# A change to a kernel

A Trainium2 kernel in raw Bass. Each change is traced through the code before it is run; then its result is given, and at the end why.

## The inputs

From the reference program:

~~~python
kernel_name = 'mk_flamingo_gated_d2_seqx_r8_337f64'
~~~

The reference program's inputs, by name, type and shape:

~~~text
x: float32 [16, 64, 512]
ctx_4096: float32 [16, 64, 512]
mask_BxSxS2_ff0: float32 [16, 64, 64]
g_xattn: float32 [2]
g_ffn: float32 [2]
L0_xattn_Wq: float32 [64, 64]
L0_xattn_bq: float32 [64]
L0_xattn_Wk: float32 [64, 64]
L0_xattn_bk: float32 [64]
L0_xattn_Wv: float32 [64, 64]
L0_xattn_bv: float32 [64]
L0_ffn_weight: float32 [512, 512]
L0_ffn_bias: float32 [512]
L0_ffn_centroids: float32 [64, 512]
L0_ffn_assignments: int32 [512]
L1_xattn_wq: float32 [512, 4096]
L1_xattn_wk: float32 [512, 1024]
L1_xattn_wv: float32 [512, 1024]
L1_xattn_wo: float32 [4096, 512]
L1_ffn_w_gate: float32 [256, 512]
L1_ffn_s_wgate: float32 [256]
L1_ffn_w_up: float32 [256, 512]
L1_ffn_s_wup: float32 [256]
L1_ffn_w_down: float32 [512, 256]
L1_ffn_s_wdown: float32 [512]
L1_ffn_inv_gate: float32 [512]
L1_ffn_inv_up: float32 [512]
L1_ffn_inv_inter: float32 [256]
~~~

## The kernel

This version passes the check below. Parts that the changes do not touch are left out, as marked.

~~~python
from contextlib import ExitStack
import numpy as np
import concourse.bass as bass
from concourse import mybir
F32 = mybir.dt.float32
F32R = mybir.dt.float32r
BF16 = mybir.dt.bfloat16
I32 = mybir.dt.int32
ALU = mybir.AluOpType
ACT = mybir.ActivationFunctionType
AX = mybir.AxisListType
P = 128
B, S, D = 16, 64, 512
TOKENS = B * S
TILES = TOKENS // P
KC = D // P
LN_EPS = 1e-5
CLUSTERS = 64
W = CLUSTERS + D
# ... lines 20 to 27 left out
def row_sums(nc, dve, c, t, s_sum, s_mv, n):
    nc.vector.bn_stats(c["bn6"][:, t, :], c["x_sb"][:, t, :]).then_inc(s_sum, 1)
    dve.wait_ge(s_sum, n + 1)
    nc.vector.bn_aggr(c["mv"][:, t, :], c["bn6"][:, t, :]).then_inc(s_mv, 1)
def variance_eps(nc, c, s_var, a=0, b=TILES):
    nc.vector.tensor_scalar(c["veps"][:, a:b], c["mv"][:, a:b, 1], LN_EPS, None, ALU.add).then_inc(s_var, 1)
def inverse_deviation(nc, pool, c, s_var, s_rstd, a=0, b=TILES, n=1):
    pool.wait_ge(s_var, n)
    nc.gpsimd.tensor_tensor(c["rstd"][:, a:b, 0], c["veps"][:, a:b], c["mhalf"][:, a:b], ALU.pow)\
      .then_inc(s_rstd, 1)
def channel_attention(nc, d, c):
    x_sb, ident, tg = c["x_sb"], c["ident"], c["tg"]
# ... lines 40 to 45 left out
    with ExitStack() as ctx:
# ... lines 47 to 50 left out
        def sem(name):
            return ctx.enter_context(nc.semaphore(name))
# ... lines 53 to 55 left out
        w_v = sb("w_v", [P, P])
        b_qk = sb("b_qk", [P, 2])
        bv = sb("bv", [P, 2, S])
        xn = sb("xn0", [P, D])
        ctx_two = sb("ctx_two", [P, 2, D])
        ctx_stk = sb("ctx_stk", [P, 2, D], F32R)
        q_stk = sb("q_stk", [P, 2, D], F32R)
        k_hi = sb("k_hi", [P, 2, D], F32R)
        k_lo = sb("k_lo", [P, 2, D], F32R)
        v_sb = sb("v_sb", [P, KC, P])
        prob = sb("prob", [P, 4, D])
        nmax = sb("nmax0", [P, 8])
        zsum = sb("zsum0", [P, 8])
        rz = sb("rz0", [P, 8])
        p_t = sb("p_t", [P, 2, KC, D])
        QK = [bank("QK0"), bank("QK1")]
        RR = [bank("RR0"), bank("RR1"), bank("RR2")]
        TP = [c["PB2"][:, p, :] for p in range(2)]
        OB = c["ROW"]
        s_x = [sem(f"x{t}_loaded") for t in range(TILES)]
        s_wq, s_wv, s_par, s_ctx = sem("w_qk_loaded"), sem("w_v_loaded"), sem("params_loaded"), sem("ctx_loaded")
        s_zero = sem("weights_zeroed")
        s_tg = sem("gates_ready")
        s_sum, s_mv, s_var, s_rstd = sem("sums_ready"), sem("mean_var_ready"), sem("var_ready"), sem("rstd_ready")
        s_wqk, s_chi, s_clo = sem("w_qk_split"), sem("ctx_hi_ready"), sem("ctx_lo_ready")
        s_xn = sem("xn_ready")
        s_qk, qk_hi, qk_free = sem("qk_done"), sem("qk_hi_ready"), sem("qk_free")
        s_v, s_vsb = sem("v_done"), sem("v_ready")
        s_r = sem("r_done")
        s_max, s_exp, s_rz, s_p = sem("max_ready"), sem("exp_done"), sem("rz_ready"), sem("prob_ready")
        s_t, pt_act, pt_dve = sem("t_done"), sem("pt_by_act"), sem("pt_by_dve")
# ... lines 87 to 93 stand in the diff
        def _(sp):
            ctx_b = d["ctx"].rearrange("(t b p) n -> t p b n", b=2, p=S)
            def load_ctx(t):
                for h in range(2):
                    sp.dma_start(ctx_two[S * h:S * h + S, :, :], ctx_b[t, :, :, :]).then_inc(s_ctx, 16)
            load_ctx(0)
            sp.wait_ge(s_zero, 1)
            for b in range(2):
                rows = slice(S * b, S * b + S)
                sp.dma_start(w_v[rows, rows], d["WvT"]).then_inc(s_wv, 16)
            for t in range(TILES):
                sp.dma_start(x_sb[:, t, :], d["x"][P * t:P * t + P, :]).then_inc(s_x[t], 16)
            with sp.Fori(1, TILES) as t:
                sp.wait_ge(s_chi, 2 * t)
                sp.wait_ge(s_clo, 2 * t)
                load_ctx(t)
            sp.dma_start(c["bias0"][:, :], d["bias0"].partition_broadcast(P)).then_inc(c["s_small"], 16)
            sp.dma_start(c["assign_i"][:, :], d["assign"].partition_broadcast(CLUSTERS)).then_inc(c["s_small"], 16)
            sp.dma_start(c["cluster_id"][:, :], d["cluster_ids"]).then_inc(c["s_small"], 16)
            load_ahead(sp, d, c)
        def outside(t):
            return isinstance(t, int) and not 0 <= t < TILES
        def later(t):
            return not (isinstance(t, int) and t == 0)
        @block.scalar
        def _(act):
            act.dma_start(w_qk[:, :, :], d["WqkT"]).then_inc(s_wq, 16)
            act.dma_start(b_qk[:, :], d["b_qk"]).then_inc(s_wq, 16)
            act.dma_start(ident[:, :], d["ident"]).then_inc(s_par, 16)
            for b in range(2):
                act.dma_start(bv[:, b, :], d["bv"].partition_broadcast(P)).then_inc(s_par, 16)
            act.dma_start(tg[:, :], d["gates"].partition_broadcast(P)).then_inc(s_tg, 16)
            def ctx_round(t, b):
                if outside(t):
                    return
                act.wait_ge(s_ctx, 32 * t + 32)
                if later(t):
                    act.wait_ge(s_qk, 4 * t + 2 * b - 2)
                nc.scalar.activation(ctx_stk[:, b, :], ctx_two[:, b, :], ACT.Copy).then_inc(s_chi, 1)
            def qk_round(t, n):
                if outside(t):
                    return
                act.wait_ge(s_qk, 4 * t + n + 1)
                if later(t):
                    act.wait_ge(s_r, 8 * t - 4 + 4 * (n // 2))
                dst, is_k = (k_hi, 1) if n % 2 else (q_stk, 0)
                nc.scalar.activation(dst[:, n // 2, :], QK[n % 2][:, :], ACT.Identity,
                                     bias=b_qk[:, is_k:is_k + 1]).then_inc(qk_hi, 1)
            def exponentials(t, u):
                if outside(t):
                    return
                act.wait_ge(s_max, 8 * t + u + 1)
                if later(t) or u >= 4:
                    act.wait_ge(s_t, 8 * t + u - 3)
                nc.scalar.activation(prob[:, u % 4, :], RR[u % 3][:, :], ACT.Exp,
                                     bias=nmax[:, u:u + 1], accum_out=zsum[:, u:u + 1]).then_inc(s_exp, 1)
            def evacuate(t, u):
                if outside(t):
                    return
                act.wait_ge(s_t, 8 * t + u + 1)
# ... lines 154 to 160 stand in the diff
                    return
                act.wait_ge(s_raw, 16)
                nc.scalar.activation(ctx_hi[:, t, :], ctx_raw[:, t, :], ACT.Copy).then_inc(s_thi, 1)
            def weight_round(t):
                if isinstance(t, int) and not 1 <= t < TILES - 1:
                    return
                act.wait_ge(s_w, 16)
                nc.scalar.activation(w_hi[:, t - 1, :], w_raw[:, t - 1, :], ACT.Copy).then_inc(s_whi, 1)
            def step(i):
                qk_round(i, 3)
                ctx_round(i + 1, 1)
                exponentials(i, 1)
                qk_round(i + 1, 0)
                exponentials(i, 2)
                exponentials(i, 3)
                eighth_round(i)
                weight_round(i)
                exponentials(i, 4)
                evacuate(i, 0)
                exponentials(i, 5)
                qk_round(i + 1, 1)
                evacuate(i, 2)
                exponentials(i, 6)
                exponentials(i, 7)
                evacuate(i, 4)
                qk_round(i + 1, 2)
                ctx_round(i + 2, 0)
                exponentials(i + 1, 0)
                evacuate(i, 6)
            ctx_round(0, 0)
            act.wait_ge(s_wq, 32)
            nc.scalar.activation(w_qk_hi[:, :, :], w_qk[:, :, :], ACT.Copy).then_inc(s_wqk, 1)
            ctx_round(0, 1)
            qk_round(0, 0)
            qk_round(0, 1)
            act.dma_start(c["ctx_raw"][:, :, :], d["ctxT"].rearrange("(k p) n -> p k n", p=P)).then_inc(s_raw, 16)
            act.dma_start(c["w_raw"][:, :, :], d["w_cl"].rearrange("(k p) n -> p k n", p=P)).then_inc(s_w, 16)
            act.wait_ge(s_tg, 16)
            nc.scalar.activation(tg[:, :], tg[:, :], ACT.Tanh).then_inc(s_tg, 1)
            qk_round(0, 2)
            exponentials(0, 0)
            ctx_round(1, 0)
            qk_round(0, 3)
            exponentials(0, 1)
            ctx_round(1, 1)
            exponentials(0, 2)
            exponentials(0, 3)
            qk_round(1, 0)
            eighth_round(0)
            exponentials(0, 4)
            evacuate(0, 0)
            exponentials(0, 5)
            qk_round(1, 1)
            evacuate(0, 2)
            exponentials(0, 6)
            exponentials(0, 7)
            evacuate(0, 4)
            qk_round(1, 2)
            ctx_round(2, 0)
            exponentials(1, 0)
            evacuate(0, 6)
            with act.Fori(1, 6) as i:
# ... lines 223 to 228 stand in the diff
            nc.vector.memset(c["mhalf"][:, :], -0.5).then_inc(s_zero, 1)
# ... lines 230 to 237 stand in the diff
                                        ALU.subtract, ALU.mult).then_inc(s_xn, 1)
            def qk_rest(t, n):
                if outside(t):
                    return
                dve.wait_ge(qk_hi, 4 * t + n + 1)
                b, is_k = n // 2, n % 2
                if is_k:
                    nc.vector.scalar_tensor_tensor(out=k_lo[:, b, :], in0=QK[1][:, :],
                                                   scalar=b_qk[:, 1:2], in1=k_hi[:, b, :],
                                                   op0=ALU.add, op1=ALU.subtract).then_inc(qk_free, 1)
                else:
                    nc.vector.scalar_tensor_tensor(out=q_stk[S:P, b, :], in0=QK[0][S:P, :],
                                                   scalar=b_qk[S:P, 0:1], in1=q_stk[S:P, b, :],
                                                   op0=ALU.add, op1=ALU.subtract).then_inc(qk_free, 1)
            def value(t):
                if outside(t):
                    return
                dve.wait_ge(s_v, t + 1)
                if later(t):
                    dve.wait_ge(s_o, t)
                nc.vector.tensor_tensor(v_sb[:, :, :], OB[:, :].rearrange("p (j c) -> p j c", j=KC),
                                        bv[:, :, :].rearrange("p b c -> p (b c)").unsqueeze(1)
                                        .broadcast_to([P, KC, P]), ALU.add).then_inc(s_vsb, 1)
            def maximum(t, u):
                if outside(t):
                    return
                dve.wait_ge(s_r, 8 * t + u + 1)
                nc.vector.tensor_reduce(nmax[:, u:u + 1], RR[u % 3][:, :], AX.X, ALU.max,
                                        negate=True).then_inc(s_max, 1)
            def inverse(t, u):
                if outside(t):
                    return
                dve.wait_ge(s_exp, 8 * t + u + 1)
                nc.vector.reciprocal(rz[:, u:u + 1], zsum[:, u:u + 1]).then_inc(s_rz, 1)
            def evacuate(t, u):
                if outside(t):
                    return
                dve.wait_ge(s_t, 8 * t + u + 1)
                if later(t):
                    dve.wait_ge(s_o, t)
                nc.vector.tensor_copy(p_t[:, u // 4, :, (u % 4) * P:(u % 4 + 1) * P],
                                      TP[1][:, :].rearrange("p (j t) -> p j t", j=KC))\
                  .then_inc(pt_dve, 1)
            def update(t):
                if outside(t) or isinstance(t, int) and t == TILES - 1:
                    return
                dve.wait_ge(s_o, t + 1)
                nc.vector.scalar_tensor_tensor(out=x_sb[:, t, :], in0=OB[:, :], scalar=tg[:, 0:1],
                                               in1=x_sb[:, t, :], op0=ALU.mult, op1=ALU.add)\
                  .then_inc(s_upd, 1)
            def new_rows(t):
                if outside(t) or isinstance(t, int) and t == TILES - 1:
# ... lines 290 to 295 stand in the diff
            def step(i):
                inverse(i, 2)
                inverse(i, 3)
                update(i - 1)
                maximum(i, 4)
                new_rows(i - 1)
                maximum(i, 5)
                evacuate(i, 1)
                inverse(i, 4)
                maximum(i, 6)
                inverse(i, 5)
                maximum(i, 7)
                qk_rest(i + 1, 1)
                evacuate(i, 3)
                inverse(i, 6)
                normalize(i + 1)
                value(i)
                inverse(i, 7)
                evacuate(i, 5)
                maximum(i + 1, 0)
                qk_rest(i + 1, 2)
                evacuate(i, 7)
                maximum(i + 1, 1)
                inverse(i + 1, 0)
                maximum(i + 1, 2)
                qk_rest(i + 1, 3)
                maximum(i + 1, 3)
                inverse(i + 1, 1)
                qk_rest(i + 2, 0)
            dve.wait_ge(s_wqk, 1)
            nc.vector.tensor_tensor(w_qk_lo[:, :, :], w_qk[:, :, :], w_qk_hi[:, :, :], ALU.subtract)\
              .then_inc(s_wqk, 1)
            dve.wait_ge(s_wq, 32)
            for t in range(2):
                old_rows(t)
            dve.wait_ge(s_mv, 2)
            variance_eps(nc, c, s_var, 0, 2)
            qk_rest(0, 0)
# ... lines 334 to 357 stand in the diff
            inverse(0, 4)
            maximum(0, 6)
            inverse(0, 5)
            maximum(0, 7)
            qk_rest(1, 1)
            evacuate(0, 3)
            inverse(0, 6)
            normalize(1)
            dve.wait_ge(s_par, 48)
            value(0)
            inverse(0, 7)
            evacuate(0, 5)
            maximum(1, 0)
            qk_rest(1, 2)
            evacuate(0, 7)
            maximum(1, 1)
            inverse(1, 0)
            maximum(1, 2)
            qk_rest(1, 3)
            maximum(1, 3)
            inverse(1, 1)
            qk_rest(2, 0)
            inverse(1, 2)
            inverse(1, 3)
# ... lines 382 to 394 stand in the diff
            normalize(2)
            value(1)
            inverse(1, 7)
            evacuate(1, 5)
            maximum(2, 0)
            qk_rest(2, 2)
            evacuate(1, 7)
            maximum(2, 1)
            inverse(2, 0)
            maximum(2, 2)
            qk_rest(2, 3)
# ... lines 406 to 412 stand in the diff
            inverse(7, 2)
            inverse(7, 3)
            update(6)
            maximum(7, 4)
            maximum(7, 5)
            evacuate(7, 1)
            inverse(7, 4)
            maximum(7, 6)
            inverse(7, 5)
# ... lines 422 to 429 stand in the diff
            for t in range(TILES - 1):
# ... lines 431 to 437 stand in the diff
                nc.vector.tensor_scalar(c["ctx_raw"][:, t, 0:D], x_sb[:, t, :], mv[:, t, 0:1], rstd[:, t, :],
                                        ALU.subtract, ALU.mult).then_inc(s_lxn, 1)
        @block.gpsimd
        def _(pool):
            def ctx_rest(t, b):
                if outside(t):
                    return
                pool.wait_ge(s_chi, 2 * t + b + 1)
                nc.gpsimd.tensor_tensor(ctx_stk[S:P, b, :], ctx_two[S:P, b, :], ctx_stk[S:P, b, :],
                                        ALU.subtract).then_inc(s_clo, 1)
                pool.wait_ge(s_clo, 2 * t + b + 1)
            def waited(t, s, n):
                if not outside(t):
                    pool.wait_ge(s, n)
            def eighth_rest(t):
                if outside(t):
                    return
                pool.wait_ge(s_thi, t + 1)
                nc.gpsimd.tensor_tensor(ctx_lo[:, t, :], ctx_raw[:, t, :], ctx_hi[:, t, :],
                                        ALU.subtract).then_inc(s_tlo, 1)
            def weight_rest(t):
                if isinstance(t, int) and not 1 <= t < TILES - 1:
                    return
                pool.wait_ge(s_whi, t)
# ... lines 462 to 468 stand in the diff
                                        rz[:, u:u + 1].broadcast_to([P, D]), ALU.mult).then_inc(s_p, 1)
            def step(i):
                probabilities(i - 1, 4)
                weight_rest(i - 1)
                probabilities(i - 1, 5)
                probabilities(i - 1, 6)
                probabilities(i - 1, 7)
                waited((i - 1), s_p, 8 * (i - 1) + 8)
                ctx_rest(i + 1, 0)
                eighth_rest(i - 1)
                probabilities(i, 0)
                waited(i, s_p, 8 * i + 1)
                ctx_rest(i + 1, 1)
                probabilities(i, 1)
                probabilities(i, 2)
                probabilities(i, 3)
            ctx_rest(0, 0)
            ctx_rest(0, 1)
            pool.wait_ge(s_zero, 2)
            inverse_deviation(nc, pool, c, s_var, s_rstd, 0, 2)
            pool.wait_ge(s_rstd, 1)
            probabilities(0, 0)
            pool.wait_ge(s_p, 8 * 0 + 1)
            ctx_rest(1, 0)
            ctx_rest(1, 1)
# ... lines 494 to 500 stand in the diff
            probabilities(0, 7)
            pool.wait_ge(s_p, 8 * 0 + 8)
            ctx_rest(2, 0)
            eighth_rest(0)
            probabilities(1, 0)
            pool.wait_ge(s_p, 8 * 1 + 1)
            ctx_rest(2, 1)
# ... lines 508 to 514 stand in the diff
            inverse_deviation(nc, pool, c, s_var2, s_rstd2, 0, TILES - 1)
        @block.tensor
        def _(pe):
            def project(t, n):
                if outside(t):
                    return
                b, w = n // 2, n % 2
                pe.wait_ge(s_clo, 2 * t + b + 1)
                if later(t) or n >= 2:
                    pe.wait_ge(qk_free, 4 * t + n - 1)
                nc.tensor.matmul(QK[w][:, :], w_qk_lo[:, w, :], ctx_stk[:, b, :], start=True, stop=False)
                nc.tensor.matmul(QK[w][:, :], w_qk_hi[:, w, :], ctx_stk[:, b, :],
                                 start=False, stop=True).then_inc(s_qk, 1)
            def values(t):
                if outside(t):
                    return
                pe.wait_ge(s_xn, t + 1)
                if later(t):
                    pe.wait_ge(s_upd, t)
                else:
                    pe.wait_ge(s_wv, 32)
                for j in range(KC):
                    mm = nc.tensor.matmul(OB[:, j * P:(j + 1) * P], xn[:, j * P:(j + 1) * P], w_v[:, :],
                                          start=True, stop=True)
                mm.then_inc(s_v, 1)
            def scores(t, u):
                if outside(t):
                    return
                b, i = u // 4, u % 4
                if i == 0:
                    pe.wait_ge(qk_free, 4 * t + 2 * b + 2)
                if u >= 3:
                    pe.wait_ge(s_exp, 8 * t + u - 2)
                elif u < 2 and later(t):
                    pe.wait_ge(s_exp, 8 * t + u - 1)
                q = q_stk[:, b, i * P:(i + 1) * P]
                nc.tensor.matmul(RR[u % 3][:, :], q, k_hi[:, b, :], start=True, stop=False)
                nc.tensor.matmul(RR[u % 3][:, :], q, k_lo[:, b, :], start=False, stop=True).then_inc(s_r, 1)
# ... lines 553 to 559 stand in the diff
                    pe.wait_ge(s_par, 48)
                for j in range(KC):
                    mm = nc.tensor.transpose(TP[u % 2][:, j * P:(j + 1) * P],
                                             prob[:, u % 4, j * P:(j + 1) * P], ident[:, :])
                mm.then_inc(s_t, 1)
# ... lines 565 to 572 stand in the diff
                        rows = slice(S * b, S * b + S)
                        mm = nc.tensor.matmul(OB[rows, :], v_sb[:, j, rows], p_t[:, b, j, :],
                                              start=(j == 0), stop=(j == KC - 1))
                mm.then_inc(s_o, 1)
            def step(i):
                transposes(i - 1, 1)
                project(i, 1)
                scores(i - 1, 6)
                scores(i - 1, 7)
                project(i, 2)
                transposes(i - 1, 2)
                transposes(i - 1, 3)
                values(i - 1)
                transposes(i - 1, 4)
                transposes(i - 1, 5)
                scores(i, 0)
                scores(i, 1)
                scores(i, 2)
                transposes(i - 1, 6)
                transposes(i - 1, 7)
                project(i, 3)
                scores(i, 3)
                project(i + 1, 0)
                outputs(i - 1)
                scores(i, 4)
                scores(i, 5)
                transposes(i, 0)
            pe.wait_ge(s_wqk, 2)
            project(0, 0)
            project(0, 1)
            project(0, 2)
# ... lines 604 to 612 left out
            with pe.Fori(1, 7) as i:
                step(i)
            for i in range(7, 9):
                step(i)
# ... lines 617 to 624 left out
def clustered_linear(nc, d, c):
    x_sb, ident, tg = c["x_sb"], c["ident"], c["tg"]
# ... lines 627 to 632 left out
    with ExitStack() as ctx:
# ... lines 634 to 637 left out
        def sem(name):
            return ctx.enter_context(nc.semaphore(name))
        xn = c["ctx_raw"][:, :, 0:D]
# ... lines 641 to 646 left out
        rz = sb("rz1", [P, 2])
# ... lines 648 to 651 left out
        assign_f = sb("assign_f", [CLUSTERS, D])
        one_hot = sb("one_hot", [CLUSTERS, D])
        selected = sb("selected", [CLUSTERS, P])
        PB2 = c["PB2"]
        TP = [PB2[:, p, :] for p in range(2)]
# ... lines 657 to 661 left out
        s_max, s_maxt, s_exp, s_rz, s_hit = (sem("max_ready"), sem("max_scaled"), sem("exp_done"),
                                             sem("rz_ready"), sem("hits_ready"))
        s_row, s_gate, s_sum = sem("row_hit_ready"), sem("row_gate_ready"), sem("hit_sum_steps")
        s_rstd = sem("last_rstd_ready")
        s_upd, s_bn, s_mv, s_var = sem("last_x_updated"), sem("last_sums"), sem("last_mean_var"), sem("last_var_ready")
# ... lines 667 to 676 left out
        def _(act):
            def split(t, p):
                act.wait_ge(s_t, t + 1)
                nc.scalar.activation(xt_hi[:, p, :, :], TP[p][:, :].rearrange("p (k t) -> p k t", k=KC),
# ... lines 681 to 697 left out
            with act.Fori(1, TILES // 2 - 1) as i:
# ... lines 699 to 704 left out
        def _(dve):
            def normalize(t, p):
                nc.vector.tensor_scalar(xn[:, p, :], x_sb[:, t, :], mv[:, t, 0:1], rstd[:, t, :],
                                        ALU.subtract, ALU.mult).then_inc(s_xn, 1)
            def split(t, p):
                dve.wait_ge(s_hi, t + 1)
                nc.vector.tensor_tensor(xt_lo[:, p, :, :], TP[p][:, :].rearrange("p (k t) -> p k t", k=KC),
                                        xt_hi[:, p, :, :], ALU.subtract).then_inc(s_lo, 1)
            def maximum(t, p):
# ... lines 714 to 717 left out
                nc.vector.tensor_scalar(nmax_t[:, p:p + 1], nmax[:, p:p + 1], INV_TEMPERATURE, None,
                                        ALU.mult).then_inc(s_maxt, 1)
# ... lines 720 to 722 left out
            def bias_b(t, p):
                nc.vector.tensor_tensor(dense[:, t, DENSE_A:D], DB[p][:, 0:HALF],
                                        bias[:, DENSE_A:D], ALU.add).then_inc(s_dense, 1)
            def hit(t, p):
                dve.wait_ge(s_exp, t + 1)
                nc.vector.reciprocal(rz[:, p:p + 1], zsum[:, p:p + 1]).then_inc(s_rz, 1)
                dve.wait_ge(s_rz, t + 1)
                nc.vector.tensor_scalar(hits[:, p, :], e_cl[:, p, :], rz[:, p:p + 1], THRESHOLD,
                                        ALU.mult, ALU.is_gt).then_inc(s_hit, 1)
# ... lines 732 to 734 left out
            def add_hits(t, p):
                nc.vector.tensor_tensor(hit_sum[:, :], hit_sum[:, :], hits[:, p, :], ALU.add)\
                  .then_inc(s_sum, 1)
                dve.wait_ge(s_sum, t + 1)
            last = TILES - 1
            nc.vector.scalar_tensor_tensor(out=x_sb[:, last, :], in0=OB[:, :], scalar=tg[:, 0:1],
                                           in1=x_sb[:, last, :], op0=ALU.mult, op1=ALU.add).then_inc(s_upd, 1)
# ... lines 742 to 748 left out
            row_sums(nc, dve, c, last, s_bn, s_mv, 0)
            dve.wait_ge(s_mv, 1)
            variance_eps(nc, c, s_var, last, TILES)
# ... lines 752 to 766 left out
            dve.wait_ge(s_rstd, 1)
            with dve.Fori(0, TILES // 2 - 2) as i:
# ... lines 769 to 785 left out
            nc.vector.tensor_scalar(row_gate[:, :, 0], row_hit[:, :, 0], tg[:, 2:3], None, ALU.mult)\
              .then_inc(s_gate, 1)
        @block.gpsimd
        def _(pool):
            for place in range(FIRST):
                if place == 1:
                    inverse_deviation(nc, pool, c, s_var, s_rstd, TILES - 1, TILES)
                split_piece(nc, pool, c, 0, place, 0, *NEXT[place][:2])
        @block.tensor
        def _(pe):
            def transposes(t, p, ahead=True):
                if ahead:
                    pe.wait_ge(s_xn, t - 1)
                for k in range(KC):
                    mm = nc.tensor.transpose(TP[p][:, k * P:(k + 1) * P], xn[:, p, k * P:(k + 1) * P],
# ... lines 801 to 817 left out
            with pe.Fori(1, TILES // 2 - 1) as i:
# ... lines 819 to 827 left out
            pe.wait_ge(s_sum, TILES - 1)
# ... lines 829 to 908 left out
def attention_and_swiglu(nc, d, c, out):
    x_sb, ident, tg = c["x_sb"], c["ident"], c["tg"]
# ... lines 911 to 913 left out
    with ExitStack() as ctx:
# ... lines 915 to 918 left out
        def sem(name):
            return ctx.enter_context(nc.semaphore(name))
# ... lines 921 to 925 left out
        wo = [sb(f"wo_{h}", [P, 2, GH, D], F32R) for h in ("hi", "lo")]
# ... lines 927 to 936 left out
        rz = sb("rz2", [P, 4])
# ... lines 938 to 951 left out
        s_masked, s_max, s_exp, s_rz, s_p = (sem("masked_ready"), sem("max_ready"), sem("exp_done"),
# ... lines 953 to 955 left out
        s_sum, s_mv, s_var, s_rstd = sem("sums_ready"), sem("mean_var_ready"), sem("var_ready"), sem("rstd_ready")
        c = c | {"wo": wo}
        magic = sb("magic", [P, 1])
        xb = sb("xb", [P, D], BF16)
# ... lines 960 to 982 left out
        wd = [[x[:, 2, D * k:D * k + D] for k in range(IC)] for x in (ctx_hi, ctx_lo)]
# ... lines 984 to 1005 left out
        def _(sp):
# ... lines 1007 to 1029 left out
            for t in range(TILES):
                sp.wait_ge(s_x, t + 1)
                sp.dma_start(out_t[t, :, :], x_sb[:, t, :]).then_inc(s_out, 16)
# ... lines 1033 to 1045 left out
        def _(pool):
            def split(*piece):
                split_piece(nc, pool, c, *piece)
            def add_linear(t):
                pool.wait_ge(s_gated, t + 1)
                nc.gpsimd.tensor_tensor(x_sb[:, t, :], x_sb[:, t, :], dense[:, t, :], ALU.add)\
# ... lines 1052 to 1062 left out
            inverse_deviation(nc, pool, c, s_var, s_rstd, 0, 4, 1)
            for t in range(5, TILES):
                add_linear(t)
            inverse_deviation(nc, pool, c, s_var, s_rstd, 4, TILES, 2)
# ... lines 1067 to 1085 left out
            def fold_rows():
                pool.wait_ge(c["s_rows"], 96)
                nc.gpsimd.tensor_scalar(row_gu[0], row_gu[0], 0.5, None, ALU.mult).then_inc(s_fold, 1)
                nc.gpsimd.tensor_tensor(row_d, row_d, tg[:, 3:4].broadcast_to([P, D]), ALU.mult).then_inc(s_fold, 1)
            def fold_gate_up(n):
                pool.wait_ge(s_wgu, 32)
                pool.wait_ge(s_fold, 2)
                nc.gpsimd.tensor_tensor(wgu_raw[n], wgu_raw[n], row_gu[n].unsqueeze(1).broadcast_to([P, KC, INNER]),
                                        ALU.mult).then_inc(s_fold, 1)
            def fold_down(k):
                pool.wait_ge(s_wd, 32)
                nc.gpsimd.tensor_tensor(wd_raw[k], wd_raw[k], row_d, ALU.mult).then_inc(s_fold, 1)
# ... lines 1098 to 1104 left out
            def probabilities(N):
                pool.wait_ge(s_rz, N + 1)
                pool.wait_ge(s_t, N - 1)
                nc.gpsimd.tensor_tensor(p_sb[:, N % 2, :, :], e_sb[:, :, :],
                                        rz[:, :].unsqueeze(2).broadcast_to([P, 4, S]), ALU.mult).then_inc(s_p, 1)
            def smooth(t, h):
# ... lines 1111 to 1115 left out
                nc.gpsimd.tensor_tensor(xs[t % 2][:, h, :], xb[:, :], inv_gu[h], ALU.mult).then_inc(s_xs, 1)
# ... lines 1117 to 1124 left out
            def inner_smooth(t):
# ... lines 1126 to 1130 left out
                nc.gpsimd.tensor_tensor(xi[t % 2], ib[:, :], inv_in, ALU.mult).then_inc(s_xi, 1)
# ... lines 1132 to 1135 left out
            def last():
# ... lines 1137 to 1158 left out
                inverse_deviation(nc, pool, c, s_var, s_rstd, 0, 0 + 1, 3 + 0)
# ... lines 1160 to 1162 left out
                inverse_deviation(nc, pool, c, s_var, s_rstd, 1, 1 + 1, 3 + 1)
# ... lines 1164 to 1168 left out
                inverse_deviation(nc, pool, c, s_var, s_rstd, 2, 2 + 1, 3 + 2)
# ... lines 1170 to 1174 left out
                inverse_deviation(nc, pool, c, s_var, s_rstd, 3, 3 + 1, 3 + 3)
# ... lines 1176 to 1183 left out
                inverse_deviation(nc, pool, c, s_var, s_rstd, 4, 4 + 1, 3 + 4)
# ... lines 1185 to 1187 left out
                inverse_deviation(nc, pool, c, s_var, s_rstd, 5, 5 + 1, 3 + 5)
# ... lines 1189 to 1195 left out
                inverse_deviation(nc, pool, c, s_var, s_rstd, 6, 6 + 1, 3 + 6)
# ... lines 1197 to 1200 left out
                inverse_deviation(nc, pool, c, s_var, s_rstd, 7, 7 + 1, 3 + 7)
# ... lines 1202 to 1231 left out
        def _(act):
            def exps(N):
                act.wait_ge(s_max, N + 1)
                if N > base + 10:
                    act.wait_ge(s_p, N)
# ... lines 1237 to 1438 left out
        def _(dve):
            def rope_parts(job, src, is_k, places, last_read):
# ... lines 1441 to 1446 left out
                nc.vector.tensor_tensor(a, v, cos.broadcast_to([P, 8, S]), ALU.mult).then_inc(s_parts, 1)
                for h in range(2):
                    rows, other = slice(S * h, S * h + S), slice(S * (1 - h), S * (1 - h) + S)
                    nc.vector.tensor_tensor(b[other], v[rows], sin[rows].broadcast_to([S, 8, S]), ALU.mult)\
# ... lines 1451 to 1464 left out
            def mask_scores(N, tile):
                dve.wait_ge(s_s, N + 1)
                own = SB_[:, 0:4 * S].rearrange("p (b r k) -> p r b k", b=2, r=2)
                m = mask[:, 2 * tile:2 * tile + 2, :].unsqueeze(1).broadcast_to([P, 2, 2, S])
# ... lines 1469 to 1474 left out
            def inverse(N):
                dve.wait_ge(s_exp, 4 * N + 4)
                nc.vector.reciprocal(rz[:, :], zsum[:, :]).then_inc(s_rz, 1)
            def probabilities(N):
                dve.wait_ge(s_rz, N + 1)
                if N >= 2:
                    dve.wait_ge(s_t, N - 1)
                nc.vector.tensor_tensor(p_sb[:, N % 2, :, :], e_sb[:, :, :],
                                        rz[:, :].unsqueeze(2).broadcast_to([P, 4, S]), ALU.mult).then_inc(s_p, 1)
# ... lines 1484 to 1498 left out
            def accumulate(N, tile):
                dve.wait_ge(s_o, N + 1)
                nc.vector.scalar_tensor_tensor(out=x_sb[:, tile, :], in0=OB[:, :], scalar=tg[:, 1:2],
                                               in1=x_sb[:, tile, :], op0=ALU.mult, op1=ALU.add)\
                  .then_inc(s_acc, 1)
            def gate_linear(t):
                nc.vector.scalar_tensor_tensor(out=dense[:, t, :], in0=dense[:, t, :],
                                               scalar=row_gate[:, t, :], in1=ROW[:, :],
                                               op0=ALU.mult, op1=ALU.mult).then_inc(s_gated, 1)
            def rows(t):
                dve.wait_ge(s_upd, t + 1)
                row_sums(nc, dve, c, t, s_sum, s_mv, t)
            def normalize_x(t):
                nc.vector.tensor_scalar(dense[:, t, :], x_sb[:, t, :], mv[:, t, 0:1], rstd[:, t, :],
                                        ALU.subtract, ALU.mult).then_inc(s_xn, 1)
# ... lines 1514 to 1524 left out
            dve.wait_ge(s_mv, 4)
            variance_eps(nc, c, s_var, 0, 4)
# ... lines 1527 to 1530 left out
            dve.wait_ge(s_rstd, 1)
# ... lines 1532 to 1539 left out
            dve.wait_ge(s_mv, TILES)
            variance_eps(nc, c, s_var, 4, TILES)
            dve.wait_ge(s_tab, 48)
            dve.wait_ge(s_rstd, 2)
# ... lines 1544 to 1575 left out
            def row_stats(t):
                dve.wait_ge(s_acc, base + 8 + t + 1)
                nc.vector.bn_stats(c["bn6"][:, t, :], x_sb[:, t, :]).then_inc(s_sum, 1)
            def mean_var(t):
                dve.wait_ge(s_sum, TILES + t + 1)
                nc.vector.bn_aggr(mv[:, t, :], c["bn6"][:, t, :]).then_inc(s_mv, 1)
            def variance(t):
                dve.wait_ge(s_mv, TILES + t + 1)
                variance_eps(nc, c, s_var, t, t + 1)
            def to_bf16(t):
                dve.wait_ge(s_rstd, 3 + t)
                if t:
                    dve.wait_ge(s_xs, 2 * t)
                nc.vector.tensor_scalar(xb[:, :], x_sb[:, t, :], mv[:, t, 0:1], rstd[:, t, :],
                                        ALU.subtract, ALU.mult).then_inc(s_xb, 1)
# ... lines 1591 to 1594 left out
            def scales(t):
# ... lines 1596 to 1599 left out
                nc.vector.tensor_scalar(sc[:, p, :], am[:, p, :], 1.0 / QMAX, 1e-8, ALU.mult, ALU.max)\
# ... lines 1601 to 1603 left out
            def gate_product(t):
                dve.wait_ge(s_th, t + 1)
                nc.vector.scalar_tensor_tensor(out=th, in0=th, scalar=1.0, in1=GATE,
                                               op0=ALU.add, op1=ALU.mult).then_inc(s_m, 1)
            def product(t):
# ... lines 1609 to 1613 left out
                nc.vector.scalar_tensor_tensor(out=prod, in0=up_bank(t), scalar=sc_gu[:, t % 2:t % 2 + 1],
                                               in1=th, op0=ALU.mult, op1=ALU.mult).then_inc(s_prod, 1)
            def inner_scales(t):
# ... lines 1617 to 1620 left out
                nc.vector.tensor_scalar(sci[:, t % 2:t % 2 + 1], ami[:, :], 1.0 / QMAX, 1e-8, ALU.mult, ALU.max)\
# ... lines 1622 to 1626 left out
            def add_down(t):
                dve.wait_ge(s_dn, t + 1)
                nc.vector.scalar_tensor_tensor(out=x_sb[:, t, :], in0=DN[t % 2][:, :], scalar=sci[:, t % 2:t % 2 + 1],
                                               in1=x_sb[:, t, :], op0=ALU.mult, op1=ALU.add).then_inc(s_x, 1)
# ... lines 1631 to 1795 left out
        def _(pe):
# ... lines 1797 to 1843 left out
            def transposes(N):
                pe.wait_ge(s_p, N + 1)
# ... lines 1846 to 2110 left out
def layer_0(nc, d, c, outer):
    with ExitStack() as ctx:
        def sb(name, shape, dt=F32):
            return ctx.enter_context(nc.sbuf_tensor(name, shape, dt))
        both = c | {
# ... lines 2116 to 2119 left out
            "bias0": sb("bias0", [P, D]),
            "assign_i": sb("assign_i", [CLUSTERS, D], I32),
# ... lines 2122 to 2125 left out
        c["PB2"] = both["PB2"] = outer.enter_context(nc.psum_tensor("PB", [P, 2, 512], F32))
        channel_attention(nc, d, both)
        clustered_linear(nc, d, both)
def program(nc, d, out):
    with ExitStack() as ctx:
        def sb(name, shape, dt=F32):
            return ctx.enter_context(nc.sbuf_tensor(name, shape, dt))
        c = {
            "x_sb": sb("x_sb", [P, TILES, D]),
# ... lines 2135 to 2139 left out
            "bn6": sb("bn6", [P, TILES, 6]),
# ... lines 2141 to 2145 left out
        c |= {
            "wk": [sb(f"wk_{h}", [P, KC, P], F32R) for h in ("hi", "lo")],
            "wv": [sb(f"wv_{h}", [P, KC, 2 * DH], F32R) for h in ("hi", "lo")],
            "wd_raw": nc.alloc_sbuf_tensor_at("wd_raw", [P, INNER // P, D], F32, offset=kv_weights),
            "wgu_raw": nc.alloc_sbuf_tensor_at("wgu_raw", [P, 2, KC, INNER], F32, offset=kv_weights + 4 * D * INNER // P),
# ... lines 2151 to 2154 left out
            "dense": sb("dense", [P, TILES, D]),
# ... lines 2156 to 2166 left out
def layout(i):
    row = lambda a: np.ascontiguousarray(a)
    t = lambda a: np.ascontiguousarray(np.asarray(a).T)
    ctx2 = np.asarray(i["ctx_4096"]).reshape(TOKENS, D)
    cos_q, sin_q = rope_tables(float(DH) ** -0.5)
    cos_k, sin_k = rope_tables(1.0)
    return {
        "x": row(np.asarray(i["x"]).reshape(TOKENS, D)),
# ... lines 2175 to 2195 left out
def kernel(**inputs):
# ... lines 2197 to 2203 left out
    out = nc.dram_tensor("out_0", (TOKENS, D), F32, kind="ExternalOutput").ap()
    program(nc, d, out)
    r = run_bass_kernel_spmd(nc, [arrays], core_ids=[0])
    return r.results[0]["out_0"].reshape(B, S, D)
~~~

## The check

Each version is built for the chip and then run in the instruction-level simulator with its race detector on. The run must end, and the outputs must be finite and agree with the reference within bounds. A version can fail by a data race, a semaphore race, a deadlock, NaN or inf, wrong values, a read of memory that it has not written, or a refusal by the build. The simulator fills memory that was never written with NaN and refuses most reads of bytes that still belong to an earlier tile.

## Change 1, to the kernel above

~~~diff
--- before.py
+++ after.py
@@ -87,7 +87,7 @@
         s_o, s_upd = sem("o_done"), sem("x_updated")
         s_raw, s_thi, s_tlo = sem("ctxT_loaded"), sem("ctxT_hi_ready"), sem("ctxT_lo_ready")
         s_w, s_whi, s_wlo = sem("w_loaded"), sem("w_hi_ready"), sem("w_lo_ready")
-        s_lxn = sem("first_xn_ready")
+        s_lxn, s_plast = sem("first_xn_ready"), sem("last_prob_by_dve")
         s_var2, s_rstd2 = sem("new_var_ready"), sem("new_rstd_ready")
         block = ctx.enter_context(nc.Block())
         @block.sync
@@ -154,7 +154,7 @@
                 if later(t):
                     act.wait_ge(s_o, t)
                 nc.scalar.activation(p_t[:, u // 4, :, (u % 4) * P:(u % 4 + 1) * P],
-                                     TP[0][:, :].rearrange("p (j t) -> p j t", j=KC),
+                                     TP[u % 2][:, :].rearrange("p (j t) -> p j t", j=KC),
                                      ACT.Copy).then_inc(pt_act, 1)
             def eighth_round(t):
                 if outside(t):
@@ -223,6 +223,7 @@
                 step(i)
             for i in range(6, 8):
                 step(i)
+            evacuate(TILES - 1, 7)
         @block.vector
         def _(dve):
             nc.vector.memset(w_v[:, :], 0.0).then_inc(s_zero, 1)
@@ -230,8 +231,8 @@
             def normalize(t):
                 if outside(t):
                     return
-                if isinstance(t, int) and t < 2:
-                    dve.wait_ge(s_rstd, t + 1)
+                if isinstance(t, int) and t <= 4:
+                    dve.wait_ge(s_rstd, 1 + t // 2)
                 if later(t):
                     dve.wait_ge(s_v, t)
                 nc.vector.tensor_scalar(xn[:, :], x_sb[:, t, :], mv[:, t, 0:1], rstd[:, t, :],
@@ -290,6 +291,10 @@
                     return
                 dve.wait_ge(s_upd, t + 1)
                 nc.vector.bn_stats(c["bn6"][:, t, :], x_sb[:, t, :]).then_inc(s_sum, 1)
+            def last_probabilities():
+                dve.wait_ge(s_rz, 8 * TILES - 1)
+                nc.vector.tensor_tensor(prob[:, 2, :], prob[:, 2, :], rz[:, 6:7].broadcast_to([P, D]),
+                                        ALU.mult).then_inc(s_plast, 1)
             def old_rows(t):
                 dve.wait_ge(s_x[t], 16)
                 row_sums(nc, dve, c, t, s_sum, s_mv, t)
@@ -334,24 +339,20 @@
             qk_rest(0, 1)
             old_rows(2)
             maximum(0, 0)
-            old_rows(3)
             qk_rest(0, 2)
             maximum(0, 1)
-            old_rows(4)
             inverse(0, 0)
             maximum(0, 2)
-            old_rows(5)
             qk_rest(0, 3)
             maximum(0, 3)
+            old_rows(3)
+            dve.wait_ge(s_mv, 4)
+            variance_eps(nc, c, s_var, 2, 4)
             normalize(0)
-            old_rows(6)
             inverse(0, 1)
             inverse(0, 2)
             inverse(0, 3)
             maximum(0, 4)
-            old_rows(7)
-            dve.wait_ge(s_mv, TILES)
-            variance_eps(nc, c, s_var, 2, TILES)
             maximum(0, 5)
             qk_rest(1, 0)
             evacuate(0, 1)
@@ -382,13 +383,19 @@
             dve.wait_ge(s_tg, 17)
             update(0)
             maximum(1, 4)
+            old_rows(4)
             new_rows(0)
             maximum(1, 5)
+            old_rows(5)
             evacuate(1, 1)
             inverse(1, 4)
             maximum(1, 6)
+            old_rows(6)
             inverse(1, 5)
             maximum(1, 7)
+            old_rows(7)
+            dve.wait_ge(s_mv, TILES)
+            variance_eps(nc, c, s_var, 4, TILES)
             qk_rest(2, 1)
             evacuate(1, 3)
             inverse(1, 6)
@@ -406,7 +413,9 @@
             maximum(2, 3)
             inverse(2, 1)
             qk_rest(3, 0)
-            with dve.Fori(2, 6) as i:
+            for i in (2, 3):
+                step(i)
+            with dve.Fori(4, 6) as i:
                 step(i)
             for i in range(6, 7):
                 step(i)
@@ -422,8 +431,9 @@
             maximum(7, 7)
             evacuate(7, 3)
             inverse(7, 6)
+            last_probabilities()
+            inverse(7, 7)
             value(7)
-            inverse(7, 7)
             evacuate(7, 5)
             new_rows(TILES - 2)
             dve.wait_ge(s_sum, 2 * TILES - 1)
@@ -431,7 +441,6 @@
                 nc.vector.bn_aggr(mv[:, t, :], c["bn6"][:, t, :]).then_inc(s_mv, 1)
             dve.wait_ge(s_mv, 2 * TILES - 1)
             variance_eps(nc, c, s_var2, 0, TILES - 1)
-            evacuate(7, 7)
             dve.wait_ge(s_tlo, TILES)
             dve.wait_ge(s_rstd2, 1)
             for t in range(2):
@@ -462,7 +471,7 @@
                 nc.gpsimd.tensor_tensor(w_lo[:, t - 1, :], w_raw[:, t - 1, :], w_hi[:, t - 1, :], ALU.subtract)\
                   .then_inc(s_wlo, 1)
             def probabilities(t, u):
-                if outside(t):
+                if outside(t) or isinstance(t, int) and (t, u) == (TILES - 1, 6):
                     return
                 pool.wait_ge(s_rz, 8 * t + u + 1)
                 nc.gpsimd.tensor_tensor(prob[:, u % 4, :], prob[:, u % 4, :],
@@ -494,7 +503,7 @@
             probabilities(0, 1)
             probabilities(0, 2)
             probabilities(0, 3)
-            inverse_deviation(nc, pool, c, s_var, s_rstd, 2, TILES, 2)
+            inverse_deviation(nc, pool, c, s_var, s_rstd, 2, 4, 2)
             probabilities(0, 4)
             probabilities(0, 5)
             probabilities(0, 6)
@@ -508,7 +517,9 @@
             probabilities(1, 1)
             probabilities(1, 2)
             probabilities(1, 3)
-            with pool.Fori(2, 7) as i:
+            step(2)
+            inverse_deviation(nc, pool, c, s_var, s_rstd, 4, TILES, 3)
+            with pool.Fori(3, 7) as i:
                 step(i)
             for i in range(7, 9):
                 step(i)
@@ -553,7 +564,13 @@
             def transposes(t, u):
                 if outside(t):
                     return
-                pe.wait_ge(s_p, 8 * t + u + 1)
+                if isinstance(t, int) and t == TILES - 1 and u >= 6:
+                    if u == 6:
+                        pe.wait_ge(s_plast, 1)
+                    else:
+                        pe.wait_ge(s_p, 8 * TILES - 1)
+                else:
+                    pe.wait_ge(s_p, 8 * t + u + 1)
                 if later(t) or u >= 2:
                     pe.wait_ge(pt_dve if u % 2 else pt_act, 4 * t + u // 2)
                 if not later(t) and not u:
@@ -565,8 +582,9 @@
             def outputs(t):
                 if outside(t):
                     return
-                pe.wait_ge(pt_act, 4 * t + 4)
-                pe.wait_ge(pt_dve, 4 * t + 4)
+                moved = isinstance(t, int) and t == TILES - 1
+                pe.wait_ge(pt_act, 4 * t + 4 + moved)
+                pe.wait_ge(pt_dve, 4 * t + 4 - moved)
                 pe.wait_ge(s_vsb, t + 1)
                 for j in range(KC):
                     for b in range(2):
~~~

### Trace

1. The diff in order.
   - New semaphore `s_plast`.
   - ACT `evacuate` reads `TP[u % 2]` instead of `TP[0]`, and ACT gains `evacuate(7, 7)` at its end.
   - `normalize` waits `s_rstd >= 1 + t // 2` for t <= 4.
   - DVE gains `last_probabilities`, on `prob[:, 2, :]` and `rz[:, 6:7]`.
   - `old_rows(4..7)` leave t=0. `old_rows(3)` moves, and `variance_eps` covers 2:4.
   - `old_rows(4..7)` land in t=1 around `new_rows(0)`, with `variance_eps` 4:8 after them.
   - DVE steps 2 and 3 are unrolled, and the Fori starts at 4.
   - In the tail `last_probabilities` comes after `inverse(7, 6)`, `inverse(7, 7)` comes before `value(7)`, and DVE `evacuate(7, 7)` goes.
   - Pool skips probability (7, 6).
   - Pool `inverse_deviation` splits into 2:4 (n=2) and 4:8 (n=3), with step(2) unrolled.
   - PE `transposes` and `outputs` get new counts for t=7.

2. ACT's evacuation: in its steps u is 0, 2, 4, 6, so `u % 2` is 0 and the bank is as before. The new call has u=7, bank TP[1]. It waits `s_t >= 64`, the increment of `transposes(7, 7)`. `s_o >= 7` guards p_t. The TP[1] reader before it is DVE `evacuate(7, 5)`. `transposes(7, 7)` waits `pt_dve >= 4*7+3 = 31`, and DVE posts 28 + 3 = 31 by then. Bank TP[1] therefore has no two users at once. ACT may read PSUM.

3. Counts in `outputs(7)`: ACT posts 28 + 4 + 1 = 33 and the wait is 28 + 4 + 1 = 33. DVE posts 31 and the wait is 31. Here t is an int, because PE runs steps 7 and 8 from a Python range. These agree.

4. rstd chain: `variance_eps` posts `s_var` 1 (0:2), 2 (2:4) and 3 (4:8), and Pool waits 1, 2 and 3. Normalize waits are t=0:1, t=1:1, t=2:2, t=3:2, t=4:3. `normalize(5)` in the Fori has a register index and no wait, but DVE already passed `s_rstd >= 3` in step(3). Is there a cycle? Pool posts the third after its step(2), which needs `inverse(2, 3)`, `s_rz` 20. DVE issues that at the start of its step(2), before `normalize(4)`. No cycle.

5. Moved `old_rows`, one at a time. The lines are `nc.vector.bn_stats(...).then_inc(s_sum, 1)`, `dve.wait_ge(s_sum, n + 1)`, `bn_aggr(...)`, with n = t. `new_rows(0)` also does `bn_stats(...).then_inc(s_sum, 1)` on the same semaphore. Does the interleaving keep n + 1 equal to the count?
   - `old_rows(0..3)`: s_sum reaches 4, each wait exact.
   - `old_rows(4)`: reaches 5, wait 5, exact.
   - `new_rows(0)`: reaches 6, with no wait on it here.
   - `old_rows(5)`: its `bn_stats` would bring 7, but the wait is 6.
   - `old_rows(6)`: brings 8, wait 7.
   - `old_rows(7)`: brings 9, wait 8.

   Before the change all eight old rows preceded `new_rows(0)`, so counts 1 to 8 were exact. Now the wait before `bn_aggr` of tile 5 is met by the increment of `new_rows(0)`, while tile 5's own `bn_stats` may still be writing `bn6[:, 5, :]`.

6. Does something else order that pair? Between `bn_stats(5)` and `bn_aggr(5)` on DVE stands only the wait for 6. The Trainium skill's VectorE page says a same-engine read after write is not made safe by the DRAIN: a following op with no semaphore can read stale data. The kernel puts an exact wait at each such place, for instance `reciprocal`, `wait_ge(s_rz, t + 1)`, then `tensor_scalar`. So the write of `bn6[:, 5, :]` and its read by `bn_aggr` are unordered. Tiles 6 and 7 have the same gap: wait 7 only proves `bn_stats(5)`, and wait 8 only proves `bn_stats(6)`.

7. Is this a semaphore race instead? All `s_sum` increments come from DVE, whose queue the skill calls strict FIFO, and the sixth is always `new_rows(0)`. The wait has one setter; it is simply one too small. The unordered memory access is the fault.

8. `mv` and `veps`: `s_mv` gets eight increments from the old rows before `wait_ge(s_mv, TILES)`, since `new_rows` does not touch it. The tail wait `s_sum >= 15` still equals 8 + 7.

9. `last_probabilities`: it waits `s_rz >= 63`, which is `inverse(7, 6)`, itself behind `s_exp >= 63`. Both `rz[:, 6:7]` and prob slot 2 are therefore ready. `transposes(7, 6)` waits `s_plast >= 1`. Both inputs are in SBUF starting at partition 0, legal for DVE.

10. Pool's count: it now posts 56 + 7 = 63 on `s_p`. `transposes(7, 7)` waits 63, reached by probability (7, 7). But Pool's step(8) also runs `waited((i - 1), s_p, 8 * (i - 1) + 8)`. With i - 1 = 7 `outside` is false, so it is `pool.wait_ge(s_p, 64)`. Who posts the 64th? DVE's replacement posts `s_plast`, and no printed line adds to `s_p` otherwise. Pool stops there for ever. `eighth_rest(7)` behind it never posts `s_tlo` 8, which DVE awaits with `wait_ge(s_tlo, TILES)`. That is a certain hang at the end of the phase.

11. Ranking: two faults stand. The hang comes only in Pool's step(8), after seven full tiles. The unordered `bn6` read comes in tile 1 on every schedule, since the sixth increment always precedes `bn_stats(5)`. With the race detector on, the earlier fault should be reported well before the run reaches the Pool wait. The forecast is a data race on `bn6[:, 5, :]` between `bn_stats` and `bn_aggr`, with the hang on `s_p` as the alternative should the detector pass the same-engine pair.

Verdict before the run: it fails with a data race (chance of passing: 2 in 100).

### Result

The version failed with a data race.

~~~text
RaceCondition: Single-core race (core 0)
READ(bn6) without proper synchronization with prior op WRITE(bn6) which is DVE instruction #60, but this READ is only synchronized with DVE instructions through #58.
Prior Instruction I-531 : DVE BNStats wait:S[x5_loaded]>=16 out=[dt.float32@bn6_set+30:[[48, 128], [1, 6]]] in=[dt.float32@x_sb_set+2560:[[4096, 128], [1, 512]]]  update:S[sums_ready]++1
Current Instruction I-533 : DVE BNStatsAggregate wait:S[sums_ready]>=6 out=[dt.float32@mv_set+10:[[16, 128], [1, 2]]] in=[dt.float32@bn6_set+30:[[48, 128], [1, 6]]]  update:S[mean_var_ready]++1
~~~

## Trying a fix

Steps 5 and 6 found it: I-531 is `bn_stats` of tile 5, I-533 its `bn_aggr`, and `sums_ready` >= 6 reaches only DVE #58. Tiles 5 to 7 must count `new_rows(0)`. Step 10's Pool wait for 64 needs 63 likewise.

~~~diff
--- before.py
+++ after.py
@@ -298,5 +298,5 @@
             def old_rows(t):
                 dve.wait_ge(s_x[t], 16)
-                row_sums(nc, dve, c, t, s_sum, s_mv, t)
+                row_sums(nc, dve, c, t, s_sum, s_mv, t + (t > 4))
             def step(i):
                 inverse(i, 2)
@@ -483,5 +483,6 @@
                 probabilities(i - 1, 6)
                 probabilities(i - 1, 7)
-                waited((i - 1), s_p, 8 * (i - 1) + 8)
+                last = isinstance(i, int) and i == TILES
+                waited((i - 1), s_p, 8 * (i - 1) + 8 - last)
                 ctx_rest(i + 1, 0)
                 eighth_rest(i - 1)
~~~

The waits for tiles 5, 6 and 7 become 7, 8 and 9, each equal to the count after that tile's own `bn_stats`, while the tail still reaches 15. Pool's final wait becomes 63, which 56 + 7 posts meet, so `s_tlo` can reach 8. Earlier steps keep their counts. The remaining risk is an ordering in left-out lines that relied on the removed DVE evacuation; the printed counts show none, so a pass is likely. Chance of passing: 86 in 100.

The patched version passed the check.

The pass confirms the two hunks together: no race on `bn6`, and the run ends. Neither was run alone, so the hang on `s_p` stays a matter of count, and the patched version was not run on a chip. The patch cures the fault and keeps every part of the change. Its `t + (t > 4)` holds only while `new_rows(0)` stands between `old_rows(4)` and `old_rows(5)`. No other printed place needs mending.

## Why change 1 failed

With all increments from one in-order queue, as here, a wait covers its own producer only if its number is at least that producer's place in the count of all increments of the semaphore. A wait that stands in that same queue right after the producer must have exactly that number, since a larger one could never be met. Before the change all eight old rows came ahead of `new_rows(0)`, and this protected them. The VectorE page of the Trainium skill says that a Vector operation can read stale what the one before wrote, the DRAIN notwithstanding. Its measured cases are other instructions, so harm to `bn_aggr` on a chip is likely, not run.

A second rule, by count: when a producer moves to another semaphore, every wait on the old one that counted its increment and asks for more than are still posted must lose it or be dropped, in `waited` as in `transposes(7, 7)`. A reader that needs that producer's work must still be ordered behind it, here by a wait on the new semaphore, as `transposes(7, 6)` does.

The trace in hindsight. The forecast was right. Steps 5 and 6 decided it and hold. Step 10's hang was not run, since the failing version stopped earlier, but its count holds: 56 + 7 = 63 increments of `s_p` against 64. The patched version waits for 63 there; the wait guards no printed work on `prob`, as `ctx_rest(9, 0)` returns at once. Step 7's reading, a data race and not a semaphore race, is borne out by the message. Tiles 6 and 7 had the same gap by count, not run.

To carry over. When blocks that raise one semaphore are interleaved anew, or one of its producers moves to another semaphore, recount every exact wait on it in the new issue order; a wait that another block's increment can meet ahead of its own producer's no longer covers that producer, and a wait for more increments than are still posted never ends.
